# A change to a kernel

A Trainium2 kernel in Tile. Each change is traced through the code before it is run; then its result is given, and at the end why.

## The inputs

From the reference program:

~~~python
kernel_name = 'mk_vit_tower_d2_tok_img256_9cb0e7'
~~~

The reference program's inputs, by name, type and shape:

~~~text
x: float32 [4, 3, 224, 224]
L0_tok_ln1_g: float32 [192]
L0_tok_ln1_b: float32 [192]
L0_tok_W1: float32 [192, 256]
L0_tok_b1: float32 [256]
L0_tok_ln2_g: float32 [256]
L0_tok_ln2_b: float32 [256]
L0_tok_Wp1: float32 [256, 256]
L0_tok_bp1: float32 [256]
L0_tok_lnp_g: float32 [256]
L0_tok_lnp_b: float32 [256]
L0_tok_Wp2: float32 [256, 256]
L0_tok_bp2: float32 [256]
L0_attn_gamma: float32 [256]
L0_attn_beta: float32 [256]
L0_attn_Wq: float32 [256, 256]
L0_attn_Wk: float32 [256, 256]
L0_attn_Wv: float32 [256, 256]
L0_attn_Wg: float32 [256, 256]
L0_attn_bg: float32 [256]
L0_attn_Wo: float32 [256, 256]
L0_attn_bo: float32 [256]
L0_ffn_router_w1: float32 [256, 128]
L0_ffn_router_b1: float32 [128]
L0_ffn_router_w2: float32 [128, 6]
L0_ffn_router_b2: float32 [6]
L0_ffn_expert_w1: float32 [6, 256, 256]
L0_ffn_expert_b1: float32 [6, 256]
L0_ffn_expert_w2: float32 [6, 256, 256]
L0_ffn_expert_b2: float32 [6, 256]
L0_ffn_expert_w3: float32 [6, 256, 256]
L0_ffn_expert_b3: float32 [6, 256]
L1_attn_W_qkv: float32 [256, 768]
L1_attn_b_qkv: float32 [768]
L1_attn_W_out: float32 [256, 256]
L1_attn_b_out: float32 [256]
L1_ffn_sW1: float32 [256, 256]
L1_ffn_sb1: float32 [256]
L1_ffn_sW2: float32 [256, 128]
L1_ffn_sb2: float32 [128]
L1_ffn_sW3: float32 [128, 256]
L1_ffn_sb3: float32 [256]
L1_ffn_eW1: float32 [4, 256, 128]
L1_ffn_eb1: float32 [4, 128]
L1_ffn_eW2: float32 [4, 128, 64]
L1_ffn_eb2: float32 [4, 64]
L1_ffn_eW3: float32 [4, 64, 256]
L1_ffn_eb3: float32 [4, 256]
L1_ffn_gW: float32 [256, 4]
L1_ffn_gb: float32 [4]
~~~

## The kernel

This version passes the check below. Parts that the changes do not touch are left out, as marked.

~~~python
import math
from contextlib import ExitStack
import concourse.bass as bass
import concourse.tile as tile
from concourse import mybir
from concourse.masks import make_identity
from concourse._compat import with_exitstack
F32 = mybir.dt.float32
I32 = mybir.dt.int32
AF = mybir.ActivationFunctionType
ALU = mybir.AluOpType
AX = mybir.AxisListType
P = 128
TT = 128
NI = 4
TPI = 6
HP = 28
SEQ = HP * HP
LEFT = SEQ - TPI * TT
NT = NI * TPI + 1
LT = NT - 1
QP = NI * HP
TOK = NI * SEQ
# ... lines 24 to 29 left out
GT = 4
# ... lines 31 to 33 left out
HALF = SEQ // 2
# ... lines 35 to 41 left out
NEARLY = -(-(2 * 2 * TPI * TT - E0 * (BLK - 1)) // BLK)
# ... lines 43 to 50 left out
def tile_vit_tower(ctx: ExitStack, tc: tile.TileContext, a: dict, out: bass.AP):
    nc = tc.nc
    const = ctx.enter_context(tc.tile_pool(name="const", bufs=1))
    res = ctx.enter_context(tc.tile_pool(name="res", bufs=1))
    small = ctx.enter_context(tc.tile_pool(name="small", bufs=3))
# ... lines 56 to 58 left out
    psum_s = ctx.enter_context(tc.tile_pool(name="psum_s", bufs=1, space=bass.MemoryType.PSUM))
# ... lines 60 to 68 left out
    def bias_relu(dst, src, bias):
        turn[0] += 1
        if turn[0] % 3:
            nc.scalar.activation(dst, src, AF.Relu, bias=bias)
        else:
            nc.vector.tensor_scalar(dst, src, bias, 0.0, ALU.add, ALU.max)
# ... lines 75 to 78 left out
    zero = const.tile([P, 1], F32, tag="zero", name="zero")
    nc.vector.memset(zero, 0.0)
    ones = const.tile([P, 1], F32, tag="ones", name="ones")
    nc.vector.memset(ones, 1.0)
# ... lines 83 to 94 left out
    before = const.tile([TT, TT], F32, tag="before", name="before")
# ... lines 96 to 99 left out
    live = const.tile([P, 1], F32, tag="live", name="live")
    nc.gpsimd.memset(live, 0.0)
    ofimage = const.tile([P, NI], F32, tag="ofimage", name="ofimage")
    nc.gpsimd.memset(ofimage, 0.0)
    for b in range(NI):
# ... lines 105 to 108 left out
    def want(key, src, n, width=P):
        rows[key] = sum(k for _, k, _ in plan)
# ... lines 111 to 122 left out
    nrows = sum(k for _, k, _ in plan)
# ... lines 124 to 171 left out
    for b in range(NI):
# ... lines 173 to 197 left out
    def ln_stats(src, n, twice=False):
        st = small.tile([TT, GT, 6], F32, tag="st", name="st")
        mv = small.tile([TT, GT, 2], F32, tag="mv", name="mv")
# ... lines 201 to 203 left out
        r = small.tile([TT, GT], F32, tag="rstd", name="rstd")
        nc.scalar.activation(r[:, :n], mv[:, :n, 1], AF.Sqrt, bias=eps[:TT])
        nc.vector.reciprocal(r[:, :n], r[:, :n])
        if twice:
            v2 = small.tile([TT, GT], F32, tag="v2", name="v2")
            nc.vector.tensor_tensor(v2[:, :n], r[:, :n], r[:, :n], ALU.mult)
            nc.vector.tensor_tensor(v2[:, :n], v2[:, :n], mv[:, :n, 1], ALU.mult)
            nc.scalar.activation(v2[:, :n], v2[:, :n], AF.Sqrt, bias=eps[:TT])
# ... lines 212 to 238 left out
    def mm_rows(tiles, xT, w, name, chunks=2):
        pm = ps_tile(name)[:TT].rearrange("p (t d) -> p t d", t=2)
        for i, t in enumerate(tiles):
# ... lines 242 to 248 left out
    def halves(tiles):
        return [tiles[i : i + 2] for i in range(0, len(tiles), 2)]
# ... lines 251 to 256 left out
    def left(x):
        return x.rearrange("p (b n) -> p b n", b=NI)[:, :, TPI * TT :]
    def left_of(x):
        return x.rearrange("p (b n) -> p b n", b=NI)[:, :, :LEFT]
# ... lines 261 to 263 left out
    pL = tokp.tile([P, 2, NI, SEG], F32, tag="pL", name="pL")
# ... lines 265 to 358 left out
    def patch_stds(k):
# ... lines 360 to 368 left out
        nc.scalar.activation(
# ... lines 370 to 372 left out
            v, AF.Sqrt, bias=eps[:QP], scale=1.0 / PD,
# ... lines 374 to 444 left out
    def pixels(c, t):
        if t == LT:
            return pL[:, c].rearrange("p b n -> p (b n)")
        n0 = t // TPI * SEQ + t % TPI * TT
        return pTf[:, c, n0 : n0 + TT]
    def first_rows(g):
        for _ in first_steps(g):
            pass
    def first_steps(g):
        tiles = turns[g]
        n = len(tiles)
        y = tokp.tile([TT, GT, D], F32, tag="y", name="y", bufs=2)
        st = small.tile([TT, GT, 6], F32, tag="st", name="st")
        mv = small.tile([TT, GT, 2], F32, tag="mv", name="mv")
# ... lines 459 to 467 left out
        r = small.tile([TT, GT], F32, tag="rstd", name="rstd")[:, :n]
        nc.vector.tensor_tensor(r, mv[:, :n, 0], mv[:, :n, 0], ALU.mult)
        nc.vector.tensor_tensor(r, r, mv[:, :n, 1], ALU.add)
        nc.scalar.activation(r, r, AF.Sqrt, bias=zero[:TT])
        nc.vector.reciprocal(r, r)
        yield
        st = small.tile([TT, GT, 6], F32, tag="st", name="st")
        mv = small.tile([TT, GT, 2], F32, tag="mv", name="mv")
# ... lines 476 to 481 left out
        yield
        r = small.tile([TT, GT], F32, tag="rstd", name="rstd")[:, :n]
        nc.scalar.activation(r, mv[:, :n, 1], AF.Sqrt, bias=eps[:TT])
# ... lines 485 to 492 left out
    def turned_rows(g):
# ... lines 494 to 496 left out
        def put(c, pt):
            nc.scalar.activation(
                xT[:, c, : n * TT], pt, AF.Silu, scale=col("lnp_g", c), bias=col("lnp_b", c)
# ... lines 500 to 510 left out
    def last_rows(g):
        sT = third.pop(g)
        tiles = turns[g]
        for two in halves(range(len(tiles))):
            nc.vector.tensor_tensor(
                some(h, [tiles[j] for j in two]),
                mm_rows(two, lambda c, j: sT[:, c, cut(j, 1)], Wp2, "pwp2"),
                over(bp2, len(two)), ALU.add,
# ... lines 519 to 521 left out
        tiles = groups[g]
        return ln_stats(lambda j: h[:, tiles[j], :], len(tiles), twice=True)
    def second_rows(g, stats):
        mv, r = stats
        xn = xns[g] = tokw.tile([TT, GT, D], F32, tag="xn", name="xn", bufs=3)
        for j, t in enumerate(groups[g]):
# ... lines 528 to 538 left out
    with tc.manual_schedule(engines=by_hand):
        steps = first_steps(n - 1)
        next(steps)
        third[n - 2] = turned_rows(n - 2)
        next(steps)
        last_rows(n - 3)
        for _ in steps:
            pass
# ... lines 547 to 552 left out
    def top2(lg, n, E, w):
        def b(x):
            return x.unsqueeze(2).to_broadcast([TT, n, E])
        def t3(tag, e=E):
            return small.tile([TT, GT, e], F32, tag=f"{tag}{E}", name=tag)[:, :n, :]
        def t2(tag):
            return small.tile([TT, GT], F32, tag=tag, name=tag)[:, :n]
# ... lines 560 to 606 left out
    def layer1_weights():
# ... lines 608 to 612 left out
                    pt[:, k, c * P : (c + 1) * P],
                    Wqkv[:, c, 2 * D + k * P : 2 * D + (k + 1) * P], ident,
                )
        bvs = w1p.tile([P, 2, P], F32, tag="bvs", name="bvs")
        for k in range(2):
            nc.vector.tensor_copy(bvs[:, k, :], col("bv", k).to_broadcast([P, P]))
        nc.vector.tensor_copy(WvT, pt)
        yield
        Wvo = w1p.tile([P, 2, D], F32, tag="Wvo", name="Wvo")
        for c in range(2):
            pw = ps_tile("pwvo")[:, :D]
            for k in range(2):
                nc.tensor.matmul(
                    pw, WvT[:, k, c * P : (c + 1) * P], Wout[:, k, :],
                    start=(k == 0), stop=(k == 1),
                )
            nc.scalar.copy(Wvo[:, c, :], pw)
        yield
        bvo = w1p.tile([P, D], F32, tag="bvo", name="bvo")
        pw = ps_tile("pbvo")[:, :D]
        for k in range(2):
            nc.tensor.matmul(pw, bvs[:, k, :], Wout[:, k, :], start=(k == 0), stop=(k == 1))
        nc.vector.tensor_copy(bvo, pw)
        bres = bout
        nc.vector.tensor_tensor(bres, bout, bvo[:TT], ALU.add)
        lw.extend((Wvo, bvo, bres))
        yield
    scale = REP / math.sqrt(CHEAD) / math.sqrt(REP * SEQ)
    keys = layer0.enter_context(tc.tile_pool(name="keys", bufs=1, reuse_waits="tile"))
    kq = keys.tile([P, 2 * TOK + 4 * SEQ], F32, tag="kq", name="kq")
    kT = kq[:, : 2 * TOK].rearrange("p (c n) -> p c n", c=2)
    qT2 = kq[:, 2 * TOK :].rearrange("p (s c n) -> p s c n", s=2, c=2)
    att = ctx.enter_context(ExitStack())
# ... lines 646 to 651 stand in the diff
    scatters = []
    def q_mm(s, o):
        if s >= NI:
            return
        pqs[s, o] = [
            mm_t(
                HALF, Wq, slice(o * P, (o + 1) * P),
                lambda c: mT[:, c, s * SEQ + i * HALF :][:, :HALF], "pq",
            )
            for i in range(2)
        ]
    def q_copy(s, o):
        if s >= NI:
            return
        if o == 0:
            qTs[s] = qT2[:, s % 2]
        for i, pq in enumerate(pqs.pop((s, o))):
            nc.scalar.copy(qTs[s][:, o, i * HALF : (i + 1) * HALF], pq)
    def gate_mm(s, o):
        pgs[s, o] = [
            mm_t(
                HALF, Wg, slice(o * P, (o + 1) * P),
                lambda c: mT[:, c, s * SEQ + i * HALF :][:, :HALF], "pg",
            )
            for i in range(2)
        ]
    def gate_act(s, o):
        gate = gates[s, o] = attr.tile([P, SEQ], F32, tag="gate", name="gate")
        for i, pg in enumerate(pgs.pop((s, o))):
            nc.scalar.activation(
                gate[:, i * HALF : (i + 1) * HALF], pg, AF.Tanh, bias=bgh[:, o : o + 1], scale=0.5
            )
    def products(s, o, ts=range(NI)):
        if s >= NI:
            return
        if s not in atts:
            atts[s] = small.tile([P, 2, NI], F32, tag="part", name="part")
        for t in ts:
            prod = attm.tile([P, SEQ], F32, tag="prod", name="prod")
            nc.vector.scalar_tensor_tensor(
# ... lines 692 to 698 stand in the diff
            start=True, stop=True,
        )
        plv = pl[:, : 2 * NI].rearrange("p (o t) -> p o t", t=NI)
        w = atts[s] = small.tile([P, 2, NI], F32, tag="att", name="att")
        mx = small.tile([P, 2], F32, tag="mx0", name="mx0")
# ... lines 704 to 714 stand in the diff
        acc, v, w = oTs[s][:, o, n0 : n0 + n], vT[:, o, n0 : n0 + n], atts[s][:, o, 0:1]
        if eng is nc.scalar:
            nc.scalar.activation(acc, v, AF.Copy, scale=w)
        else:
            nc.vector.tensor_scalar(acc, v, w, None, ALU.mult)
    def values(s, o, n0, n, ts=range(1, NI)):
        acc = oTs[s][:, o, n0 : n0 + n]
        for t in ts:
            nc.vector.scalar_tensor_tensor(
                acc, vT[:, o, t * SEQ + n0 : t * SEQ + n0 + n], atts[s][:, o, t : t + 1], acc,
                ALU.mult, ALU.add,
            )
        if NI - 1 in ts:
            nc.vector.scalar_tensor_tensor(
                acc, gates[s, o][:, n0 : n0 + n], 1.0, acc, ALU.add, ALU.mult
            )
    oL = attr.tile([P, 2, NI, SEG], F32, tag="oL", name="oL", bufs=1)
    nc.gpsimd.memset(oL, 0.0)
    def keep_left(s):
        nc.vector.tensor_copy(oL[:, :, s, :LEFT], oTs[s][:, :, TPI * TT :])
    def attended(s, two):
        if s not in sums:
            sums[s] = [
                small.tile([TT, TPI + 1], F32, tag=tag, name=tag) for tag in ("nm7", "ss7", "r7")
            ]
        nm, ss, r = sums[s]
        pm = mm_rows(
            two, lambda c, j: (
                oL[:, c].rearrange("p b n -> p (b n)") if j == TPI else oTs[s][:, c, cut(j, 1)]
            ), Wo, "pwo"
        )
        for i, j in enumerate(two):
            ht = h[:, s * TPI + j, :]
            nc.vector.scalar_tensor_tensor(
                ht, pm[:, i, :], 1.0, ht, ALU.mult, ALU.add, accum_out=nm[:, j : j + 1]
            )
        part = nm[:, two[0] : two[-1] + 1]
        nc.vector.tensor_scalar(part, part, -1.0 / D, None, ALU.mult)
        for j in two:
            nc.scalar.activation(
                junk, h[:, s * TPI + j, :], AF.Square, bias=nm[:, j : j + 1],
                accum_out=ss[:, j : j + 1],
            )
    def scales_of(u):
        b, j0, n = u
        nm, ss, r = (x[:, j0 : j0 + n] for x in sums[b])
        nc.scalar.activation(r, ss, AF.Sqrt, scale=1.0 / D, bias=eps[:TT])
    def shifts_of(u):
        b, j0, n = u
# ... lines 764 to 772 stand in the diff
            dst, src = rows0[b][:, j, :], h[:, b * TPI + j, :]
            m, v = nm[:, j : j + 1], r[:, j : j + 1]
            if both and j % 2:
                nc.vector.tensor_scalar(dst, src, v, m, ALU.mult, ALU.add)
            else:
                nc.scalar.activation(dst, src, AF.Identity, scale=v, bias=m)
    def pieces(u):
        b, j0, n = u
        return [(k, min(GT, n - k)) for k in range(0, n, GT)]
    def turn_part(u, both=False):
        b, j0, n = u
        def put(c, pt):
            dst = xT[:, c, cut(k, m)]
            if both and c:
                nc.vector.tensor_copy(dst, pt)
            else:
                nc.scalar.copy(dst, pt)
        xT = turned0[u] = route.tile([P, 2, SEQ], F32, tag="xT0", name="xT0")
        for k, m in pieces(u):
            transposed(rows0[b][:, j0 + k : j0 + k + m], m, put)
    def router(u):
        xT = turned0[u]
        rT = turned0[u] = route.tile([P, SEQ], F32, tag="rT0", name="rT0")
        for k, m in pieces(u):
            nc.scalar.activation(
                rT[:, cut(k, m)],
                mm_t(m * TT, rw1, slice(0, P), lambda c: xT[:, c, cut(k, m)], "pr"),
                AF.Relu, bias=col("router_b1"),
            )
    def router_logits(u):
        b, j0, n = u
        rT = turned0.pop(u)
        pr = psum_s.tile([P, 512], F32, tag="pss", name="plg")
        for j in range(n):
            nc.tensor.matmul(
                pr[:TT, j * E0 : (j + 1) * E0], rT[:, cut(j, 1)], rw2, start=True, stop=True
            )
        logits0[u] = pr[:TT, : n * E0].rearrange("p (j e) -> p j e", e=E0)
    running = [None]
    def choose(u):
        b, j0, n = u
        def t7(tag, *shape):
            return small.tile([TT, *shape], F32, tag=tag, name=tag)
        def wide(x):
            return x.unsqueeze(2).to_broadcast([TT, n, E0])
        rk = rank[E0][:TT].unsqueeze(1).to_broadcast([TT, n, E0])
        lg = t7("lg7", n, E0)
        nc.vector.tensor_tensor(lg, logits0.pop(u), over(rb2, n), ALU.add)
        m = t7("m7", n)
        nc.vector.tensor_reduce(m, lg, AX.X, ALU.max)
        nc.vector.tensor_tensor(lg, lg, wide(m), ALU.subtract)
        sel = t7("sel7", 2, n, E0)
        nc.vector.scalar_tensor_tensor(sel[:, 0], lg, 0.0, rk, ALU.is_equal, ALU.mult)
        nc.vector.tensor_reduce(m, sel[:, 0], AX.X, ALU.max)
        nc.vector.tensor_tensor(sel[:, 0], sel[:, 0], wide(m), ALU.is_equal)
        left = t7("left7", n, E0)
        nc.vector.scalar_tensor_tensor(left, sel[:, 0], -1e30, lg, ALU.mult, ALU.add)
        second = t7("second7", n)
        nc.vector.tensor_reduce(second, left, AX.X, ALU.max)
        nc.vector.tensor_tensor(sel[:, 1], left, wide(second), ALU.is_equal)
        nc.vector.tensor_tensor(sel[:, 1], sel[:, 1], rk, ALU.mult)
        nc.vector.tensor_reduce(m, sel[:, 1], AX.X, ALU.max)
        nc.vector.tensor_tensor(sel[:, 1], sel[:, 1], wide(m), ALU.is_equal)
        if b * TPI + j0 + n == NT:
            nc.vector.tensor_scalar(sel[:, :, n - 1], sel[:, :, n - 1], live, None, ALU.mult)
        tiles = t7("tiles7", n + 1, E0)
        if running[0] is None:
            nc.vector.memset(tiles[:, 0, :], 0.0)
        else:
            nc.vector.tensor_copy(tiles[:, 0, :], running[0])
        nc.vector.tensor_tensor(tiles[:, 1:, :], sel[:, 0], sel[:, 1], ALU.add)
        if n == 6:
            odd = tiles[:, :6].rearrange("p (k i) e -> p k i e", i=2)
            nc.vector.tensor_tensor(odd[:, :, 1], odd[:, :, 1], odd[:, :, 0], ALU.add)
            nc.vector.tensor_tensor(
                tiles[:, 2:4], tiles[:, 2:4], over(tiles[:, 1], 2), ALU.add
            )
            nc.vector.tensor_tensor(tiles[:, 6], tiles[:, 6], tiles[:, 5], ALU.add)
            nc.vector.tensor_tensor(tiles[:, 4:], tiles[:, 4:], over(tiles[:, 3], 3), ALU.add)
        else:
            for j in range(n):
                nc.vector.tensor_tensor(tiles[:, j + 1], tiles[:, j + 1], tiles[:, j], ALU.add)
        running[0] = tiles[:, n, :]
        picked[u] = sel, tiles
        mixed[u] = lg, second
    def count(u):
        b, j0, n = u
        sel, tiles = picked[u]
        pc = psum_s.tile([P, 512], F32, tag="pss", name="pcount")
        out_ = pc[:TT, : n * E0]
        for k in range(2):
            nc.tensor.matmul(
                out_, before, sel[:, k].rearrange("p j e -> p (j e)"), start=(k == 0), stop=False
            )
        nc.tensor.matmul(
            out_, allones[:TT, :TT], tiles[:, :n, :].rearrange("p j e -> p (j e)"), start=False, stop=True
        )
        picked[u] = sel, out_.rearrange("p (j e) -> p j e", e=E0)
    def send(u):
        b, j0, n = u
        t0 = b * TPI + j0
        sel, before_ = picked.pop(u)
        at = small.tile([TT, n, E0], F32, tag="at7", name="at7")
        nc.vector.tensor_tensor(at, before_, over(base0, n), ALU.add)
        nc.vector.tensor_tensor(
            sel, sel, at.unsqueeze(1).to_broadcast([TT, 2, n, E0]), ALU.mult
        )
        place = small.tile([TT, 2, n], F32, tag="place7", name="place7")
        nc.vector.tensor_reduce(place, sel, AX.X, ALU.add)
        if t0 + n == NT:
            nc.vector.tensor_tensor(place[:, :, n - 1], place[:, :, n - 1], spare, ALU.add)
        nc.vector.tensor_copy(pos[:, :, t0 : t0 + n], place)
        for j in range(n):
            for k in range(2):
                put = nc.gpsimd.indirect_dma_start(
                    out=xrows[:, :],
                    out_offset=bass.IndirectOffsetOnAxis(
                        ap=pos[:, k, t0 + j : t0 + j + 1], axis=0
                    ),
                    in_=rows0[b][:, j0 + j, :], in_offset=None,
                )
                tc.declare_no_dep(put.ins, group="scatter", reason="distinct rows")
                tc.add_to_no_dep_group("scatter", put.ins)
                if b >= 2:
                    tc.declare_no_dep(put.ins, group="early block", reason="distinct rows")
                    tc.add_to_no_dep_group("late scatter", put.ins)
                scatters.append(put.ins.name)
    def rows_in_all():
        often = small.tile([TT, QMAX, E0], F32, tag="often", name="often", bufs=1)
        nc.vector.tensor_copy(often, running[0].unsqueeze(1).to_broadcast([TT, QMAX, E0]))
        pn = psum_s.tile([P, 512], F32, tag="pss", name="ptotal")[:NQ, :1]
        nc.tensor.matmul(
            pn, often.rearrange("p q e -> p (q e)"), ones[:TT], start=True, stop=True
        )
        return pn
    def numbered(these):
        pp = psum_s.tile([P, 512], F32, tag="pss", name="pplace")[:NQ, :1]
        nc.tensor.matmul(pp, before[:NQ, :NQ], these, start=True, stop=True)
        place = small.tile([NQ, 1], F32, tag="place", name="place", bufs=1)
        nc.vector.tensor_copy(place, pp)
        return place
    def meta_of(these, place, n):
        here = small.tile([NQ, NBLK], F32, tag="here", name="here", bufs=1)[:, :n]
        nc.vector.tensor_scalar(here, blk[:, :n], place, these, ALU.is_equal, ALU.mult)
        pm = psum_s.tile([P, 512], F32, tag="pss", name="pmeta")
        for k in range(3):
            nc.tensor.matmul(
                pm[:1, k * n : (k + 1) * n], tcol[:, k + 1 : k + 2], here, start=True, stop=True
            )
        meta = small.tile([1, 3, n], I32, tag=f"meta{n}", name="meta", bufs=1)
        nc.vector.tensor_tensor(
            meta, pm[:1, : 3 * n].rearrange("r (k i) -> r k i", k=3), shift[:, :, :n], ALU.add
        )
        return meta
    metas = {}
# ... lines 928 to 940 stand in the diff
        pn = rows_in_all()
        yield
        some_, used = flag("some"), flag("used")
        nc.vector.tensor_tensor(some_, pn, tcol[:, 0:1], ALU.is_gt)
        nc.vector.scalar_tensor_tensor(
            used, pn, -float(SMALL), tcol[:, 0:1], ALU.add, ALU.is_gt
        )
        nc.vector.tensor_tensor(some_, some_, used, ALU.subtract)
        nc.vector.tensor_tensor(used, used, taken, ALU.subtract)
        place = numbered(used)
        yield
        metas[1] = meta_of(used, place, NFULL - NEARLY)
        over_ = flag("over")
        nc.vector.tensor_scalar(
            over_, place, float(NFULL - NEARLY), used, ALU.is_ge, ALU.mult
        )
        nc.vector.tensor_tensor(some_, some_, over_, ALU.add)
        yield
        pp = psum_s.tile([P, 512], F32, tag="pss", name="psmall")[:NQ, :2]
        nc.tensor.matmul(pp[:, 0:1], before[:NQ, :NQ], some_, start=True, stop=True)
        nc.tensor.matmul(pp[:, 1:2], before[:NQ, :NQ], over_, start=True, stop=False)
        nc.tensor.matmul(pp[:, 1:2], allones[:NQ, :NQ], some_, start=False, stop=True)
        place2 = flag("place2", 2)
        nc.vector.tensor_copy(place2, pp)
        heres = flag("heres", 2 * NSMALL).rearrange("r (i n) -> r i n", i=2)
        for i, these in enumerate((some_, over_)):
            nc.vector.tensor_scalar(
                heres[:, i], blk[:, :NSMALL], place2[:, i : i + 1], these,
                ALU.is_equal, ALU.mult,
            )
        yield
        pm = psum_s.tile([P, 512], F32, tag="pss", name="pmetas")
# ... lines 973 to 979 left out
        meta = small.tile([1, 3, NSMALL], I32, tag="metas", name="meta", bufs=1)
# ... lines 981 to 985 left out
        yield
    def mix1(u):
        lg, second = mixed[u]
        nc.scalar.activation(lg, lg, AF.Exp)
        nc.scalar.activation(second, second, AF.Exp)
    def mix2(u):
        b, j0, n = u
        lg, second = mixed[u]
        z = small.tile([TT, n], F32, tag="z7", name="z7")
        nc.vector.tensor_reduce(z, lg, AX.X, ALU.add)
        nc.vector.reciprocal(z, z)
        nc.vector.scalar_tensor_tensor(second, second, 1.0, z, ALU.subtract, ALU.mult)
        nc.scalar.activation(second, second, AF.Exp)
    def mix3(u):
        b, j0, n = u
        t0 = b * TPI + j0
        lg, second = mixed.pop(u)
        first = wk[:, 0, t0 : t0 + n]
        z = small.tile([TT, n], F32, tag="z7", name="z7")
        nc.vector.tensor_scalar(z, second, 1.0, None, ALU.add)
        nc.vector.reciprocal(first, z)
        nc.vector.tensor_tensor(wk[:, 1, t0 : t0 + n], second, first, ALU.mult)
    def turn_second(g):
# ... lines 1009 to 1012 left out
        at = slice(t0 // TPI * SEQ + t0 % TPI * TT, t0 // TPI * SEQ + (t0 % TPI + 3) * TT)
        def put(c, pt):
            def to(dst, src):
                nc.scalar.activation(
                    dst, src, AF.Identity, scale=col("gamma", c), bias=col("beta", c)
# ... lines 1018 to 1027 left out
    def projected(g, w, dst):
        n = len(groups[g])
        t0 = groups[g][0]
        at = slice(t0 // TPI * SEQ + t0 % TPI * TT, t0 // TPI * SEQ + (t0 % TPI + 3) * TT)
# ... lines 1032 to 1037 left out
            if n > 3:
                nc.scalar.copy(left(dst[:, o, :]), left_of(pm[:, 3 * TT :]))
    def keys_values(g):
        projected(g, Wk, kT)
        if g + 2 < len(groups):
            stats = second_norm(g + 2)
        if g == 0:
            third[n - 1] = turned_rows(n - 1)
        turn_second(g + 1)
        projected(g, Wv, vT)
        if g == 0:
            last_rows(n - 1)
        if g + 2 < len(groups):
            second_rows(g + 2, stats)
        t0 = groups[g][0]
        for ht, k in ((h[:, t0 : t0 + 3, :], 3), (h[:, LT:, :], 1))[: len(groups[g]) - 2]:
            nc.vector.tensor_tensor(ht, ht, over(bo, k), ALU.add)
    with tc.manual_schedule(engines=by_hand):
        turn_second(0)
        last_rows(n - 2)
        second_rows(1, second_norm(1))
        keys_values(0)
        for g in range(1, len(groups)):
            keys_values(g)
            if g == 1:
                for o in range(2):
                    q_mm(0, o)
                    q_copy(0, o)
            if g % 2 and g + 1 < len(groups):
                for o in range(2):
                    products(0, o, [g // 2])
    front.close()
    route = attention.enter_context(
# ... lines 1071 to 1131 stand in the diff
    order = [(0, i) for i in range(NEARLY)] + [(1, i) for i in range(FIRST)]
    order += [(2, i) for i in range(NSMALL)]
    order += [(1, i) for i in range(FIRST, NFULL - NEARLY)]
    def meta(k, i):
        which, j = order[i]
        return metas[which][0:1, k, j : j + 1]
    def pieces_of(i):
        return 1 if order[i][0] == 2 else 2
    def load(i):
        if i >= NBLK:
            return
        row = rowof[i] = nc.sync.value_load(meta(0, i), min_val=0, max_val=DUMMY)
        n = pieces_of(i)
        x = inT[i] = work[0].tile([P, 2, D], F32, tag="xb", name="xb", bufs=4)[:, :n]
        get = nc.sync.dma_start(
            out=x, in_=xrows[bass.ds(row, n * P), :].rearrange("(t p) d -> p t d", p=P)
        )
        if i < NEARLY:
            tc.declare_no_dep(get.ins, group="late scatter", reason="distinct rows")
            tc.add_to_no_dep_group("early block", get.ins)
        for name in scatters[: scattered if i < NEARLY else None]:
            tc.add_manual_dep(
                get.ins, name,
                mybir.DependencyInfo(
                    mybir.DependencyClass.Sync, mybir.DependencyReason.DATA
                ),
                reason="rows scattered",
            )
    def own_weights(i):
        if i >= NBLK:
            return
        off = nc.vector.value_load(meta(1, i), min_val=0, max_val=(E0 - 1) * EW)
        w = own[i] = work[0].tile([P, EW], F32, tag="own", name="own", bufs=3)
# ... lines 1165 to 1177 left out
    def hidden(i, k):
# ... lines 1179 to 1183 left out
        for o in range(2):
            pm = ps_tile("pb")[:, :n]
            for c in range(2):
                nc.tensor.matmul(
                    pm, wm[:, c, o * P : (o + 1) * P], src[:, c, :],
                    start=(c == 0), stop=(c == 1),
                )
            b = w[:, 6 * D + 2 * k + o : 6 * D + 2 * k + o + 1]
            if o == 0 or i < NEARLY:
                nc.scalar.activation(dst[:, o, :], pm, AF.Relu, bias=b)
            else:
                nc.vector.tensor_scalar(dst[:, o, :], pm, b, 0.0, ALU.add, ALU.max)
        (hid2 if k else h1s)[i] = dst
    def rows_back(i):
        src, w = hid2.pop(i), own.pop(i)
        wm = w[:, 4 * D : 6 * D].rearrange("p (c n) -> p c n", c=2)
        n = pieces_of(i)
        pm = ps_tile("pyb").rearrange("p (t d) -> p t d", t=2)[:, :n]
        for t in range(n):
            for c in range(2):
                nc.tensor.matmul(
                    pm[:, t, :], src[:, c, t * P : (t + 1) * P], wm[:, c, :],
                    start=(c == 0), stop=(c == 1),
                )
        off = nc.vector.value_load(meta(2, i), min_val=0, max_val=(E0 - 1) * D)
        y = work[0].tile([P, 2, D], F32, tag="yb", name="yb")[:, :n]
        nc.vector.tensor_tensor(
            y, pm, eb3[:, bass.ds(off, D)].unsqueeze(1).to_broadcast([P, n, D]), ALU.add
        )
        put = nc.sync.dma_start(
            out=yrows[bass.ds(rowof.pop(i), n * P), :].rearrange("(t p) d -> p t d", p=P), in_=y
        )
        tc.declare_no_dep(put.ins, group="fetched", reason="other rows")
    s = NI - 1
# ... lines 1218 to 1232 stand in the diff
    ewf[0] = ew.rearrange("p e n -> p (e n)")
    eb3 = work[0].tile([P, E0 * D], F32, tag="eb3", name="eb3", bufs=1)
    nc.gpsimd.dma_start(
        out=eb3, in_=a["L0_ffn_expert_b3"].rearrange("e n -> (e n)").partition_broadcast(P)
    )
    with tc.manual_schedule(engines=by_hand | {ENG.SP}):
        for i, name in enumerate(("expert_w1", "expert_w2", "expert_w3")):
            for c in range(2):
                nc.sync.dma_start(
                    out=ew[:, :, (2 * i + c) * D : (2 * i + c + 1) * D],
                    in_=a[f"L0_ffn_{name}"].rearrange("e (c p) n -> c p e n", p=P)[c],
                )
        for i in range(4):
            load(i)
        first_value(s, 0, 0, GN, nc.vector)
        first_value(s, 1, 0, GN, nc.scalar)
        rows_of_part(u)
        mix1(past)
        values(s, 0, 0, GN)
        values(s, 1, 0, GN)
        turn_part(u)
        mix2(past)
        for o in range(2):
            first_value(s, o, *rest, nc.scalar)
        values(s, 0, *rest, range(1, 3))
        attended(s, [0, 1])
        values(s, 0, *rest, range(3, NI))
        attended(s, [2, 3])
        mix3(past)
        values(s, 1, *rest)
        keep_left(s)
        router(u)
        scales_of(ua)
        router_logits(u)
        attended(s, [4, 5])
        shifts_of(ua)
        rows_of_part(ua)
        attended(s, [6])
# ... lines 1271 to 1273 left out
        choose(u)
        turned(0)
        turn_part(ua)
        own_weights(0)
        scales_of(ub)
        count(u)
        hidden(0, 0)
        shifts_of(ub)
        rows_of_part(ub, both=True)
        own_weights(1)
        turned(1)
        router(ua)
        send(u)
        hidden(0, 1)
        turn_part(ub, both=True)
        router_logits(ua)
# ... lines 1290 to 1293 left out
        choose(ua)
        router(ub)
        turned(2)
        hidden(1, 1)
        count(ua)
        hidden(2, 0)
        send(ua)
        rows_back(1)
        load(5)
        router_logits(ub)
# ... lines 1304 to 1306 left out
        choose(ub)
# ... lines 1308 to 1311 left out
        count(ub)
        turned(4)
        hidden(3, 1)
        send(ub)
# ... lines 1316 to 1319 left out
        steps = later_blocks()
        hidden(4, 1)
        next(steps)
        hidden(5, 0)
        next(steps)
        rows_back(4)
        next(steps)
# ... lines 1327 to 1331 left out
        next(steps)
        hidden(6, 0)
        next(steps)
        rows_back(5)
        load(9)
        for v in (u, ua, ub):
            mix1(v)
        hidden(6, 1)
        for v in (u, ua, ub):
            mix2(v)
        for v in (u, ua, ub):
            mix3(v)
# ... lines 1344 to 1350 left out
    units = [(b, j0, 3) for b in range(NI) for j0 in (0, 3)]
    LU = len(units)
    units.append((NI - 1, TPI, 1))
    XW = D + 8
    linear = ctx.enter_context(ExitStack())
    lina = linear.enter_context(
        tc.tile_pool(name="lina", bufs=2, side="right", reuse_waits="tile")
# ... lines 1358 to 1367 left out
    xaM = lina.tile([TT, NI, D + 2], F32, tag="xaM", name="xaM", bufs=1)
    for xa in (*xas, xaL):
        nc.gpsimd.memset(xa[:, :, D : D + 2], 1.0)
    xTs, qTs, uks, qks, sums, gs, kvos, stats, ys = ({} for _ in range(9))
    def fetch(u):
        if u >= len(units):
            return
        b, j0, n = units[u]
        y = ys[u] = own_of(lina, u, [TT, UT, 2, D], "ys", 3)
        for j in range(n):
            for k in range(2):
                t = b * TPI + j0 + j
# ... lines 1380 to 1385 left out
    def stats_one(u, j):
        if u >= len(units) or j >= units[u][2]:
            return
        b, j0, n = units[u]
        t = b * TPI + j0 + j
# ... lines 1391 to 1403 left out
        if j == 0:
            st = small.tile([TT, GT, 6], F32, tag="st", name="st")
            mv = small.tile([TT, GT, 2], F32, tag="mv", name="mv")
            stats[u] = st, mv
        st, mv = stats[u]
        nc.vector.bn_stats(st[:, j, :], h[:, b * TPI + j0 + j, :])
# ... lines 1410 to 1413 left out
    def norm_root(u):
        if u >= len(units):
            return
        b, j0, n = units[u]
        st, mv = stats.pop(u)
        r = small.tile([TT, GT], F32, tag="rstd", name="rstd")
        nc.scalar.activation(r[:, :n], mv[:, :n, 1], AF.Sqrt, bias=eps[:TT])
        stats[u] = mv, r
    def norm_rows(u):
        if u >= len(units):
            return
        b, j0, n = units[u]
        t0 = b * TPI + j0
# ... lines 1427 to 1439 left out
    def residual(u):
        b, j0, n = units[u]
        ht = h[:, b * TPI + j0 :][:, :n]
# ... lines 1443 to 1453 left out
    after = {}
    for u, (b, j0, n) in enumerate(units[:2]):
        last = (b * TPI + j0 + n) * TT
        most = {2: 8, 3: 13}[-(-last // BLK)]
        after[u] = order.index((1, most - 1))
    after[LU] = after[2] = NBLK - 1
    assert after[0] < after[1] < NBLK - 1
    with tc.manual_schedule(engines={ENG.DVE, ENG.SP, ENG.Pool}):
        own_weights(NEARLY)
        turned(NEARLY)
        for i in range(NEARLY, NBLK + 1):
# ... lines 1465 to 1477 left out
            for u, wait, two in ((0, 2, 1), (1, 2, 2)):
                j = (i - 1 - after[u] - wait) * two
                for k in range(j, j + two):
                    if 0 <= k < units[u][2]:
                        stats_one(u, k)
                    elif k == units[u][2]:
# ... lines 1484 to 1524 left out
    def gate(g):
# ... lines 1526 to 1528 left out
        pg = psum_s.tile([P, 512], F32, tag="pss", name="pgate")[:, :TT]
# ... lines 1530 to 1537 left out
        pt = psum_s.tile([P, 512], F32, tag="pss", name="pgT1")[:TT, : 32 * n]
        nc.tensor.transpose(pt, gT[: 32 * n], ident[: 32 * n, : 32 * n])
        lg = small.tile([TT, GT, E1], F32, tag="lg1", name="lg1")[:, :n]
# ... lines 1541 to 1548 left out
        pt = psum_s.tile([P, 512], F32, tag="pss", name="pws")[: 32 * n, :TT]
# ... lines 1550 to 1574 left out
    def qk_mm(u, j):
        if u not in qks:
            qks[u] = own_of(lin, u, [TT, UT, 2 * D], "qk", 2)
            sumsof[u] = (
                small.tile([TT, GT, 2], F32, tag="ss", name="ss"),
                small.tile([TT, GT], F32, tag="s4", name="s4"),
# ... lines 1581 to 1597 left out
    def q_k(u, j0, j1):
        n = units[u][2]
        for j in range(j0, min(j1, n)):
# ... lines 1601 to 1607 left out
    def root(u):
        n = units[u][2]
        s4 = sumsof[u][1]
        nc.scalar.activation(s4[:, :n], s4[:, :n], AF.Sqrt, bias=zero[:TT])
# ... lines 1612 to 1642 left out
    def fold(u, sq):
        b, j0, n = units[u]
        if j0 == 0:
# ... lines 1646 to 1662 left out
    def k_x_tiles(b):
        for c in range(2):
            pg = pgxs[b, c] = ps_tile("pukx")[:, : D + 2]
            for j in range(TPI):
# ... lines 1667 to 1677 left out
    def k_norm(b):
        acc = sums.pop(b)
        pn = psum_s.tile([P, 512], F32, tag="pss", name="pn")
        for c in range(2):
            of_c = slice(c * P, (c + 1) * P)
            nc.tensor.matmul(pn[:, c : c + 1], acc[:, of_c], ones[:TT], start=True, stop=False)
# ... lines 1684 to 1687 left out
        kn = small.tile([P, 2], F32, tag="kn", name="kn")
        nc.scalar.activation(kn, pn[:, :2], AF.Sqrt, scale=float(REP), bias=zero)
# ... lines 1690 to 1692 left out
    def k_x_out(b, kn):
        g = gs[b] = lin.tile([P, 2, D + 2], F32, tag="g", name="g")
        for c in range(2):
            nc.vector.tensor_scalar(
                g[:, c, :], pgxs.pop((b, c)), kn[:, c : c + 1], REP / math.sqrt(REP * SEQ),
# ... lines 1698 to 1714 left out
    def kv_out(b, gT):
        g = gs.pop(b)
        kvo = kvos[b] = lin.tile([P, 2, D], F32, tag="kvo", name="kvo", bufs=NI)
# ... lines 1718 to 1727 left out
    def rows_out(u):
        b, j0, n = units[u]
        xT, qT, kvo = xTs.pop(u), qTs.pop(u), kvos[b]
        for two in halves(range(n)):
            pm = ps_tile("pout")[:TT].rearrange("p (t d) -> p t d", t=2)
            for i, j in enumerate(two):
# ... lines 1734 to 1743 left out
            t = b * TPI + j0 + two[0]
            ht = h[:, t : t + len(two), :]
            done = nc.vector.tensor_tensor(ht, pm[:, : len(two), :], ht, ALU.add)
        return done
    def rows_left():
# ... lines 1749 to 1752 left out
        for c in range(2):
            for b in range(NI):
# ... lines 1755 to 1760 left out
    steps = layer1_weights()
    with tc.manual_schedule(engines=by_hand | {ENG.Pool}):
# ... lines 1763 to 1778 left out
        for b in range(NI):
# ... lines 1780 to 1788 left out
        next(steps)
# ... lines 1790 to 1792 left out
        next(steps)
# ... lines 1794 to 1798 left out
        next(steps)
# ... lines 1800 to 1879 left out
    with tc.tile_pool(name="ffn1", bufs=2) as work:
# ... lines 1881 to 1883 left out
        for g, tiles in enumerate(parts):
# ... lines 1885 to 1895 left out
            def second(e1, r):
# ... lines 1897 to 1903 left out
                nc.scalar.activation(e2, p2[:, :m], AF.Relu, bias=col("eb2_1", r))
# ... lines 1905 to 1914 left out
            pms = [ps_tile("ps3")[:TT, :D] for _ in range(n)]
# ... lines 1916 to 1921 left out
            steps = [(r, j) for r in range(E1 // 2) for j in range(n)]
            if g == len(parts) - 1:
                steps.sort(key=lambda x: x[1])
            for r, j in steps:
# ... lines 1926 to 1929 left out
            for j, t in enumerate(tiles):
                nc.vector.tensor_tensor(h[:, t, :], pms[j], h[:, t, :], ALU.add)
                b, i = divmod(t, TPI)
                eng = nc.scalar if g == len(parts) - 1 and j % 2 else nc.sync
                cuts = [(b, i * TT, 0, TT)]
                if t == LT:
                    cuts = [(k, TPI * TT, k * SEG, LEFT) for k in range(NI)]
# ... lines 1937 to 1952 left out
def kernel(**inputs):
# ... lines 1954 to 1964 left out
    out = nc.dram_tensor("out_0_dram", (NI, REP * SEQ, D), F32, kind="ExternalOutput").ap()
# ... lines 1966 to 1969 left out
~~~

## The check

Each version is built for the chip and then run in the instruction-level simulator with its race detector on. The run must end, and the outputs must be finite and agree with the reference within bounds. A version can fail by a data race, a semaphore race, a deadlock, NaN or inf, wrong values, a read of memory that it has not written, or a refusal by the build. The simulator fills memory that was never written with NaN and refuses most reads of bytes that still belong to an earlier tile. Tile gives a tile its slot at its first write; tiles of one tag take their slots in the order in which the code first writes them, while other ready work may be reordered; a deadlock over slots is found when the kernel is built. The race detector takes semaphore waits and drains, with what follows from them, as order. Queue order serves between TensorE's matmuls and transposes, except in the row-tile case below; on another engine it does not order a compute instruction's write after an earlier compute instruction's read, whatever the distance. It also counts as data races, when nothing orders them, two engines on one PSUM bank and 32-partition quadrant, reads included; two matmuls from different row tiles of one tiling mode into one bank and quadrant; and two Pool instructions in which different Q7 cores both read or both write the same 16 partitions, the cores being counted from each operand's start partition. A wait on an engine's compute instruction covers its earlier compute instructions. Most reads of SBUF or PSUM bytes last written under another tensor's name are refused, padding included.

## Change 1, to the kernel above

~~~diff
--- before.py
+++ after.py
@@ -646,6 +646,7 @@
     attm = att.enter_context(tc.tile_pool(name="attm", bufs=2, reuse_waits="tile"))
     mT = attm.tile([P, 2, TOK], F32, tag="mT", name="mT", bufs=1)
     bgh = small.tile([P, 2], F32, tag="bgh", name="bgh", bufs=1)
+    spot = small.tile([1, 1], F32, tag="spot", name="spot", bufs=1)
     nc.vector.tensor_scalar(bgh, col2("bg"), 0.5, None, ALU.mult)
     qTs, gates, atts, oTs, sums, rows0, turned0, logits0, picked, mixed = ({} for _ in range(10))
     pqs, pgs = {}, {}
@@ -692,7 +693,7 @@
                 prod, qTs[s][:, o, :], 1.0, kT[:, o, t * SEQ : (t + 1) * SEQ],
                 ALU.mult, ALU.mult, accum_out=atts[s][:, o, t : t + 1],
             )
-    def weights_of_images(s):
+    def shares_before(s):
         pl = psum_s.tile([P, 512], F32, tag="pss", name="pl")
         nc.tensor.matmul(
             pl[:, : 2 * NI], headmask, atts[s].rearrange("p o t -> p (o t)"),
@@ -704,11 +705,18 @@
         nc.vector.tensor_reduce(mx, plv, AX.X, ALU.max)
         nc.vector.tensor_tensor(w, plv, mx.unsqueeze(2).to_broadcast([P, 2, NI]), ALU.subtract)
         nc.scalar.activation(w, w, AF.Exp, scale=scale)
+        return mx
+    def shares_after(s, mx):
+        w = atts[s]
         nc.vector.tensor_reduce(mx, w, AX.X, ALU.add)
         nc.vector.reciprocal(mx, mx)
         nc.vector.scalar_tensor_tensor(
             w, w, 0.5, mx.unsqueeze(2).to_broadcast([P, 2, NI]), ALU.mult, ALU.mult
         )
+    def weights_of_images(s):
+        shares_after(s, shares_before(s))
+    def roots_next():
+        nc.scalar.activation(spot, ones[:1], AF.Sqrt, bias=zero[:1])
     def first_value(s, o, n0, n, eng):
         if s not in oTs:
             oTs[s] = attr.tile([P, 2, SEQ], F32, tag="oT", name="oT")
@@ -764,9 +772,11 @@
         nm, ss, r = (x[:, j0 : j0 + n] for x in sums[b])
         nc.vector.reciprocal(r, r)
         nc.vector.tensor_tensor(nm, nm, r, ALU.mult)
-    def rows_of_part(u, both=False):
+    def rows_of_part(u, both=False, part=None):
         b, j0, n = u
         nm, ss, r = sums[b]
+        if part:
+            j0, n = part[0], part[1] - part[0]
         if j0 == 0:
             rows0[b] = route.tile([TT, TPI + 1, D], F32, tag="xn0", name="xn0", bufs=2)
         for j in range(j0, j0 + n):
@@ -928,13 +938,16 @@
     taken = small.tile([NQ, 1], F32, tag="taken", name="taken", bufs=1)
     def early_blocks():
         pn = rows_in_all()
+        yield
         full = small.tile([NQ, 1], F32, tag="full", name="full", bufs=1)
         nc.vector.scalar_tensor_tensor(
             full, pn, -float(BLK), tcol[:, 0:1], ALU.add, ALU.is_ge
         )
         place = numbered(full)
+        yield
         nc.vector.tensor_scalar(taken, place, float(NEARLY), full, ALU.is_lt, ALU.mult)
         metas[0] = meta_of(full, place, NEARLY)
+        yield
     def flag(name, n=1):
         return small.tile([NQ, n], F32, tag=name, name=name, bufs=1)
     def later_blocks():
@@ -1071,61 +1084,76 @@
         tc.tile_pool(name="route", bufs=1, side="right", reuse_waits="tile")
     )
     junk = route.tile([TT, D], F32, tag="junk", name="junk")
+    def added_rows(s):
+        roots_next()
+        past = (s - 2, 0, TPI)
+        if s > 1:
+            products(s, 0, [NI - 1])
+            choose(past)
+        for k, two in enumerate(halves(range(TPI))):
+            if s == 1:
+                products(s, 0, (range(2), [2], [3])[k])
+            elif k == 2:
+                products(s, 1, [0])
+            attended(s - 1, two)
+        if s > 1:
+            count(past)
+    def weighed(s):
+        u, past = (s - 1, 0, TPI), (s - 2, 0, TPI)
+        gate_mm(s, 0)
+        products(s, 1, range(2) if s == 1 else [1])
+        scales_of(u)
+        if s > 1:
+            send(past)
+        shifts_of(u)
+        products(s, 1, range(2, NI))
+        gate_act(s, 0)
+        q_mm(s + 1, 0)
+        q_copy(s + 1, 0)
+        rows_of_part(u, part=(0, 3))
+        mx = shares_before(s)
+        products(s + 1, 0, range(2))
+        shares_after(s, mx)
+        products(s + 1, 0, [2])
+        rows_of_part(u, part=(3, 5))
+        gate_mm(s, 1)
+        for o in range(2):
+            first_value(s, o, 0, SEQ, nc.scalar)
+        rows_of_part(u, part=(5, TPI))
+        gate_act(s, 1)
+        q_mm(s + 1, 1)
+        q_copy(s + 1, 1)
+        values(s, 0, 0, SEQ)
+        if s > 1:
+            mix1(past)
+            mix2(past)
+        turn_part(u)
+        router(u)
+        router_logits(u)
+        values(s, 1, 0, SEQ)
+        keep_left(s)
+        if s > 1:
+            mix3(past)
     with tc.manual_schedule(engines=by_hand):
-        for s in range(NI - 1):
-            u = (s - 1, 0, TPI) if s else None
-            past = (s - 2, 0, TPI) if s >= 2 else None
-            if u:
-                scales_of(u)
-            if s == 0:
-                for o in range(2):
-                    products(0, o, [NI - 1])
-                weights_of_images(0)
-            gate_mm(s, 0)
-            gate_mm(s, 1)
-            gate_act(s, 0)
-            if s:
-                products(s, 1, range(2))
-            if u:
-                shifts_of(u)
-                rows_of_part(u)
-                products(s, 1, range(2, NI))
-            if s:
-                weights_of_images(s)
-            if u:
-                turn_part(u)
-            first_value(s, 0, 0, SEQ, nc.vector)
-            first_value(s, 1, 0, SEQ, nc.scalar)
-            gate_act(s, 1)
-            if past:
-                mix1(past)
-            if u:
-                router(u)
-                router_logits(u)
-            values(s, 0, 0, SEQ)
-            q_mm(s + 1, 0)
-            q_copy(s + 1, 0)
-            if past:
-                mix2(past)
-            if u:
-                choose(u)
-                count(u)
-            q_mm(s + 1, 1)
-            q_copy(s + 1, 1)
-            values(s, 1, 0, SEQ, range(1, 3))
-            if u:
-                send(u)
-            if past:
-                mix3(past)
-            values(s, 1, 0, SEQ, range(3, NI))
-            keep_left(s)
-            products(s + 1, 0, range(2))
-            for k, two in enumerate(halves(range(TPI))):
-                attended(s, two)
-                if k < 2:
-                    products(s + 1, 0, [2 + k])
-            if s == 2:
-                early_blocks()
+        for o in range(2):
+            products(0, o, [NI - 1])
+        weights_of_images(0)
+        gate_mm(0, 0)
+        gate_mm(0, 1)
+        gate_act(0, 0)
+        first_value(0, 0, 0, SEQ, nc.vector)
+        first_value(0, 1, 0, SEQ, nc.scalar)
+        gate_act(0, 1)
+        values(0, 0, 0, SEQ)
+        for o in range(2):
+            q_mm(1, o)
+            q_copy(1, o)
+        values(0, 1, 0, SEQ)
+        keep_left(0)
+        for s in range(1, NI - 1):
+            added_rows(s)
+            weighed(s)
+        added_rows(NI - 1)
     ewf, work, scattered = [None], [None], len(scatters)
     own, rowof, inT, hid2, h1s = ({} for _ in range(5))
     FIRST = 3
@@ -1218,15 +1246,24 @@
     past, u, ua, ub = (s - 2, 0, TPI), (s - 1, 0, TPI), (s, 0, GT), (s, GT, TPI + 1 - GT)
     rest = (GN, SEQ - GN)
     with tc.manual_schedule(engines=by_hand):
+        products(s, 1, [1])
         scales_of(u)
+        send(past)
+        steps = early_blocks()
+        next(steps)
         gate_mm(s, 0)
+        shifts_of(u)
+        products(s, 1, [2])
+        next(steps)
+        products(s, 1, [3])
+        next(steps)
+        gate_act(s, 0)
+        mx = shares_before(s)
         gate_mm(s, 1)
-        gate_act(s, 0)
-        products(s, 1, range(2))
-        shifts_of(u)
+        for _ in steps:
+            pass
         gate_act(s, 1)
-        products(s, 1, range(2, NI))
-        weights_of_images(s)
+        shares_after(s, mx)
     att.close()
     work[0] = layer0.enter_context(tc.tile_pool(name="blocks", bufs=2, reuse_waits="tile"))
     ew = keys.tile([P, E0, EW], F32, tag="kq", name="ew")
~~~

### Trace

1. The hunks in order.
- 646: new tile `spot` [1,1] in `small`, bufs=1.
- 692, 704: `weights_of_images` is split into `shares_before`/`shares_after` (tags "pss", "att", "mx0", "part"); `roots_next` writes `spot`.
- 764: `rows_of_part` gains `part`, overriding `j0, n` (tag "xn0", bufs=2).
- 928: three yields in `early_blocks` ("pss" tiles ptotal, pplace, pmeta).
- 1071: the loop is rebuilt as `added_rows`/`weighed`; `choose`, `count`, `send` now run one image later; `early_blocks()` is dropped here; `scattered` follows.
- 1218: `send(past)` and `early_blocks` steps enter the last block.

2. `spot`: ScalarE Sqrt of `ones[:1]` with bias `zero[:1]`, SBUF fp32, both memset near the top. Three writes, no read. Tile tracks the repeated writes; the value 1.0 is finite.

3. Are the image scores complete before each `shares_before`? s=1: `added_rows(1)` gives o=0 t=0,1,2,3; `weighed(1)` gives o=1 t=0,1 then 2,3. s=2: `weighed(1)` gives o=0 t=0,1 and 2; `added_rows(2)` gives o=0 t=3 and o=1 t=0 (k==2); `weighed(2)` gives o=1 t=1,2,3. s=3: `weighed(2)` gives o=0 t=0..2, `added_rows(3)` o=0 t=3 and o=1 t=0, the last block t=1,2,3. All eight columns are written once each time. `q_copy(s+1,0)` precedes `products(s+1,0,..)`, `q_copy(s+1,1)` precedes `added_rows(s+1)`. `qT2[:, s % 2]` for s+1 overwrites that of s-1, whose products ended in the earlier round.

4. `rows_of_part` parts: (0,3) gives j=0..2 and allocates `rows0[b]`; (3,5) gives 3,4; (5,6) gives 5. `nm`, `r` are the full `sums[b]` tiles indexed by j, so the six rows are covered. Slots of "xn0": rows0[0] in `weighed(1)`, rows0[1] in `weighed(2)` after `send((0,0,6))`, rows0[2] in the SP block after `send((1,0,6))`. Two slots suffice.

5. The single "pss" slot (`psum_s` bufs=1): each tile's readers must not sit behind the next tile's readers in a hand-ordered queue.
- pl(0): read in `weights_of_images(0)`. pl(1): read inside `shares_before(1)`.
- plg(0), end of `weighed(1)`: read by `choose((0,0,6))` in `added_rows(2)`, no "pss" tile in between.
- pcount(0), end of `added_rows(2)`: read by `send` early in `weighed(2)`, before pl(2).
- plg(1) is read by `choose` in `added_rows(3)`; pcount(1) by `send(past)` in the last block.
- ptotal is written at the first `next`; `full` reads it at the second, then pplace is written and copied; the third `next` writes pmeta and reads it; then pl(3).
TensorE waits at pcount only for VectorE work that comes earlier, so no cycle arises here. The fourth resumption, `for _ in steps`, merely ends the generator.

6. Tags in `small` (bufs=3). "lg7"/"second7": image 0 is chosen in `added_rows(2)` and released by mix1..3 in `weighed(2)`; image 1 is chosen in `added_rows(3)` and mixed as `past` in the SP block, before `choose(u)`; then u, ua, ub hold three slots as before. "nm7/ss7/r7": sums[0] is finished in `weighed(1)`, sums[1] in `weighed(2)`; sums[2] is finished in the SP block before sums[3] is first written. "part" and "att": at most two live. "tiles7": `running[0]` is read by the next `choose` and by `often`; at most two live.

7. Tags in `attr` and `route`. The `attr` pool line is left out. "oT": oTs[s] is first written in `weighed(s)` after `attended(s-1)` in `added_rows(s)`, the same succession as before. "gate": gate(s,0), gate(s,1) follow `values(s-1, ..)` in code order. "xT0", "rT0" are consumed within `weighed`. No lifetime is longer than in the passing order.

8. `ps_tile` holds. Its slot count is left out. In `weighed`, `gate_mm(s,0)` holds two tiles until `gate_act(s,0)`; `q_mm` is copied at once; `gate_mm(s,1)` comes after both. The old order held four (`gate_mm(s,0)`, `gate_mm(s,1)`), so pressure is lower. `gate_act(s,1)` on ScalarE sits behind `first_value`, which needs `shares_after` on VectorE, which needs the Exp issued earlier on ScalarE. The chain points backwards throughout.

9. Does `early_blocks` see the same totals? Old: called at the end of s==2, after `choose((1,0,6))`, so `running[0]` counts images 0 and 1. New: called after `added_rows(3)`, whose `choose(past)` is (1,0,6). The totals match, and agree with `2 * 2 * TPI * TT` in `NEARLY`. `running[0]` is read at the first `next`, before `choose(u)` for image 2.

10. `scattered = len(scatters)` is evaluated right after the first manual block. Old: `send((0,0,6))` at s=1 and `send((1,0,6))` at s=2, each 6×2 DMAs, so 24. New: `weighed(1)` sends nothing, `weighed(2)` sends image 0, `added_rows(3)` has no send. The count is 12. `send(past)` for image 1 runs in the last block, after the assignment; hunk 1218 does not reassign `scattered`, and the diff touches none of the lines between. Its 12 names land at indices 12..23.

11. What then orders the early loads after image 1's scatters? `load(i)` for `i < NEARLY` adds manual edges only for `scatters[:scattered]`, image 0's twelve. The automatic edges remain to be tested. In `send`, `declare_no_dep(put.ins, group="scatter")` removes edges among the scatters; the "early block"/"late scatter" declarations apply only `if b >= 2`. Image 1 has b=1, so it is not in "late scatter". `load` declares no dependence only against "late scatter". No printed line removes the read-after-write edge from image 1's scatters, `out=xrows[:, :]`, to the read of `xrows[bass.ds(row, n*P), :]`. The loads come later in code order than `send(past)`.

12. Is that automatic edge enough? The manual loop with reason "rows scattered" runs over every scatter, for late blocks over all of them. That suggests the access history keeps less than all mutually unordered writers. The tracker's handling of a no-dependence group is not printed, and the Trainium skill does not say. If only the latest writer is kept, the load waits on scatter 23 and on 0..11. Scatters 12..22 then have no stated edge. The Trainium skill, "DMA: Bandwidth & Descriptors", states that DMAs on one queue are not ordered and only the full completion count of a DMA shows its data landed.

13. Is there an indirect order? The load's `row` comes from `metas[0]`, via pmeta, pplace, ptotal and `running[0]`: VectorE and TensorE work, none of it waiting on a scatter. `att.close()` frees `attm` (mT, prod), which the scatters do not touch. The readers of rows0[1] are awaited by a later "xn0" tile: rows0[2] takes rows0[0]'s slot, and rows0[3], which waits for them, comes after `load(0..3)` in code and on another engine. The early blocks are full blocks made of rows of images 0 and 1, so they read some of the rows these scatters write.

14. Weighing. Slots, PSUM succession, score coverage and routing totals all close. The one dropped guard is printed: `scattered` falls from 24 to 12, and the early SP loads lose their explicit waits on image 1's twelve Pool scatters into `xrows`. A pass would need the loads to be ordered after all twelve. Without that, the race detector meets an unordered DMA write and DMA read in DRAM at the first early load, on every schedule, ahead of any stale value or NaN. The forecast is a data race.

Verdict before the run: it fails with a data race (chance of passing: 27 in 100).

### Result

The version passed the check. It also gave the right result on a Trainium2 chip.

## Why change 1 passed

A near version deadlocked:

~~~text
DeadlockException: Deadlock detected!
Tile ew_2338 (needed by I-2343, InstDMACopy from kernel.py::1278) is waiting for a slot of tag 'kq' of pool 'keys' (bufs=1); all of that tag's slots are held by kq_1254.
Tile ptotal_2237 (needed by I-2238, InstMatmult from kernel.py::914) is waiting for a slot of tag 'pss' of pool 'psum_s' (bufs=1); all of that tag's slots are held by pcount_2228.
If the tiles on a line above must be live at the same time, raise bufs= for their tag or give some of them another tag.
  line 2003, in kernel: with tile.TileContext(nc) as tc:
~~~

From that version to this one:

~~~diff
--- before.py
+++ after.py
@@ -1247,15 +1247,15 @@
     rest = (GN, SEQ - GN)
     with tc.manual_schedule(engines=by_hand):
+        products(s, 1, [1])
+        scales_of(u)
+        send(past)
         steps = early_blocks()
         next(steps)
         gate_mm(s, 0)
-        products(s, 1, [1])
-        scales_of(u)
-        next(steps)
+        shifts_of(u)
         products(s, 1, [2])
-        shifts_of(u)
-        send(past)
         next(steps)
         products(s, 1, [3])
+        next(steps)
         gate_act(s, 0)
         mx = shares_before(s)
~~~

The tightest place is tag "pss": `psum_s` has `bufs=1`. `added_rows(NI - 1)` ends with `count(past)`, so `pcount` holds the slot, and its only reader is `nc.vector.tensor_tensor(at, before_, over(base0, n), ALU.add)` in `send`. The first `next(steps)` writes `ptotal`, which needs that slot.

The deciding rule comes from the code and the message: under `manual_schedule`, the reader that frees a one-slot tag must not stand behind an instruction that needs the next tile. This version calls `send(past)` before `steps = early_blocks()`, so `pcount` is released first.

The near version calls `send(past)` after two `next(steps)`. The second puts `full`, which reads `ptotal`, on VectorE ahead of `at`. `ptotal_2237` waits for `pcount_2228`, `pcount` waits for `at`, `at` stands behind `full`, and `full` waits for `ptotal`. The wait of `ew_2338` on `kq_1254` likely follows from this: the last `products` calls read `kT` and stand behind `full`. The build finds the cycle, so no program results.

The other risk is `scattered`, now 12 instead of 24. Image 1's scatters write `xrows` before `load(0)` in code order, and only `if b >= 2` exempts scatters from the early loads. The race detector found those accesses ordered, likely through Tile's own read-after-write edges; no output names the edge.

The trace in hindsight. A false part is the forecast of step 14, which grew from a conditional in step 12: "If only the latest writer is kept, the load waits on scatter 23 and on 0..11." The condition was a guess about the builder, drawn from the mere presence of the `add_manual_dep` loop. Step 13 found no second chain, and step 14 turned the guess into a race "on every schedule".

Step 11 had already pointed the right way: "No printed line removes the read-after-write edge". The code supports it. `load` opts out with `declare_no_dep(get.ins, group="late scatter", ...)`, which is needed only where Tile draws edges between scatters and loads on `xrows`, and image 1 (b=1) is not in that group. This suggests that such edges exist, not that one is kept for each of the twelve scatters; only the clean run shows those accesses ordered. The count of 24 falling to 12 is right; the kernel before the change passes with 24, and no run of this change with 24 restored is shown.

Step 5 named the real guard, "pcount(1) by `send(past)` in the last block", without ranking it. Step 7's "No lifetime is longer" is too wide: "xn0" in `route` now lives until a `send` one image later, which step 4 covered.

To carry over. When calls are reordered inside `manual_schedule` around a one-slot PSUM tag, check that each tile's last reader comes before any instruction on the same engine that needs the next tile. When a list of manual dependences shrinks, check whether a printed `declare_no_dep` also removes the automatic edge for that pair; where none does, the shorter list alone is weak ground for forecasting a race.
